# A change to a kernel

A Trainium2 kernel in raw Bass. Each change is traced through the code before it is run; then its result is given, and at the end why.

## The inputs

From the reference program:

~~~python
kernel_name = 'mk_sandwich_d1_jaxref_r8_b0f2b5'
~~~

The reference program's inputs, by name, type and shape:

~~~text
L0_attn_x: float32 [8, 256, 256]
L0_attn_Wq: float32 [256, 256]
L0_attn_Wk: float32 [256, 64]
L0_attn_Wv: float32 [256, 64]
L0_attn_Wo: float32 [256, 256]
L0_attn_b_out: float32 [256]
L0_ffn_w_router: float32 [8, 256]
L0_ffn_wg: float32 [8, 640, 256]
L0_ffn_wu: float32 [8, 640, 256]
L0_ffn_wd: float32 [8, 256, 640]
L0_ffn_sg: float32 [2, 640, 256]
L0_ffn_su: float32 [2, 640, 256]
L0_ffn_sd: float32 [2, 256, 640]
~~~

## The kernel

This version passes the check below. Parts that the changes do not touch are left out, as marked.

~~~python
from contextlib import ExitStack
import concourse.bass as bass
from concourse import mybir
F32 = mybir.dt.float32
F32R = mybir.dt.float32r
BF16 = mybir.dt.bfloat16
U32 = mybir.dt.uint32
ALU = mybir.AluOpType
ACT = mybir.ActivationFunctionType
AXX = mybir.AxisListType.X
P = 128
NB = 8
NT = 16
NG = 8
NE = 8
IC = 5
TG = 4
SUB = (2 * NT * P + NE * (P - 1)) // P
WIDE = (SUB - NE + 1) // 2
SLIM = SUB - 2 * WIDE
UNITS = [u for _, u in sorted([((2 * k + 1) / (2 * WIDE), (2 * k, 2)) for k in range(WIDE)] +
                              [((2 * j + 1) / (2 * SLIM), (2 * WIDE + j, 1)) for j in range(SLIM)])]
NK = len(UNITS)
DENSE = TG * IC
CHUNKS = [(0, c % IC, 1) for c in range(DENSE)]
for k in range(NK):
    CHUNKS += [(k + 1, m, 1) for m in range(IC)] if UNITS[k][1] == 2 else [(k + 1, 0, 2), (k + 1, 2, 2), (k + 1, 4, 1)]
LAST = len(CHUNKS)
CHUNKS += [(NK + 1, c % IC, 1) for c in range(DENSE)]
NC = len(CHUNKS)
AHEAD = 20000
PIECES = ((0, 2), (2, 4), (4, 5))
EPS = 1e-5
LEAD = 7
START = -24
LAGS = (8, 12)
LAG = 16
EARLY = 55
SOON = 16
SHARED = 8
WARM = {"mean": (12,), "f_qkv": (0, 0, 0, 34), "early": (14, 5, 4, 3, 3, 3, 3), "late": (6,)}
JOIN = 64
LAST4 = NT - 4
SCALE = 8 ** -0.5
NEVER = -1e30
FRONT = {"f_stats": -96, "f_dev": -93, "f_qkv": -78, "f_taken": -78, "f_rope": -74, "f_first": -69, "f_second": -67, "f_third":
# ... lines 47 to 51 left out
BACK = {"b_turn": 46, "b_turned": 45, "b_out": 53, "b_taken": 54, "b_dev": 55, "b_add": 57, "b_stats2": 61, "b_dev2": 63,
        "b_norm2": 66, "b_turn2": 70, "b_high": 69, "b_low": 68, "b_route": 75, "b_kept": 73}
ORDER = "x a 2 b d l s1 s0 m0 s2 w m1 v t V m2 m3 s3 T W"
PICKS = ((0, 14), (14, 2))
TAILS = (3, 2, 1, 2, 2, 3, 1, 1, 3, 3, 1, 2, 1, 3)
RANK, TOKEN, ROWS0 = 11, 17, 19.0
PICK = {3: [(0, 0)], 4: [(0, 1)], 5: [(0, 2), (0, 3), (0, 4)], 6: [(0, 5), (0, 6)], 7: [(0, 7), (0, 8)], 8: [(0, 9), (1, 0), (1,
        1)], 9: [(1, 2), (1, 3), (1, 4), (1, 5), (1, 6), (1, 7), (1, 8), (1, 9)]}
CHOOSE = {9: [0], 10: [1, 2, 3, 4, 5, 6, 7, 8], 12: [9, 10, 11, 12], 13: [13, 14], 14: [15], 15: [16, 17, 18, 19],
          17: [20, 21], 18: [22]}
def sequence(c):
    return CHUNKS[c][0]
def first_of(q):
    return [c[0] for c in CHUNKS].index(q)
def narrow(c):
    return DENSE <= c < LAST and UNITS[sequence(c) - 1][1] == 1
def wide_of(c):
    return 128 * CHUNKS[c][2] if narrow(c) else 256 if DENSE <= c < LAST else 512
def ends(c):
    return CHUNKS[c][1] + CHUNKS[c][2] == IC
def user(q, m):
    return max(c for c in range(NC) if CHUNKS[c][0] == q and CHUNKS[c][1] <= m < CHUNKS[c][1] + CHUNKS[c][2])
# ... lines 74 to 95 left out
def plan():
# ... lines 97 to 101 left out
    def sides(n):
        for b in range(NB):
            for stages, lag in (((FRONT0, FRONT1)[b] if b < 2 else FRONT, LAGS[b] if b < 2 else LAG), (BACK, 16)):
                for what, at in stages.items():
                    for T in range(2):
                        if n == max(32 * b + at + lag * T, 4 * START):
                            out.append((what, 2 * b + T))
                            if out[-1] == ("f_dev", 1):
                                out.append(("mean", 0))
# ... lines 111 to 165 left out
    for c in range(NC + 4):
# ... lines 167 to 191 left out
        if c < NC and not narrow(c):
            out.append(("hh", c))
        if c + 0.5 == ROWS0:
            out.append(("xt", 0))
        if rows and not narrow(c):
            out.append(("xt", sequence(c)))
        if 2 <= c < NC + 2:
            out.append(("down", c - 2))
            if LAST <= c - 2 < NC - 1 and ends(c - 2):
                tg = (c - 2 - LAST) // IC
                stats.extend(range(4 * tg, 4 * tg + 4))
        out.extend(("pick", p, k) for p, k in PICK.get(c, ()))
        out.extend(("choose", k) for k in CHOOSE.get(c, ()))
# ... lines 205 to 209 left out
            done = stats[:2]
            stats = stats[2:]
            out.extend(("o_stats", i) for i in done)
        elif c == NC + 1:
            for t in range(4):
                out.append(("last", LAST4 + t))
            out.extend(("finish", LAST4 + t) for t in range(4))
    return out
def banks(stages):
    use, after, lates, pair, count, ring, crossed = {}, {}, {}, {}, [0] * 8, [3, 4, 5, 6], 0
    for s in stages:
        if s[0] == "ring":
            ring = list(s[1])
        elif s[0] in ("mean", "f_qkv", "early", "late", "turn", "back", "b_turn", "b_out", "b_turn2", "b_route"):
            n = 2 if s[0] == "late" else 1
            b = min((b for b in ring if b + n - 1 in ring), key=lambda b: max(ring.index(b + m) for m in range(n)))
            wide = max(pair.get(b + m, 0) for m in range(n))
            for m in range(n):
                ring.remove(b + m)
                ring.append(b + m)
            if n == 2:
                lates[s[1]] = (b, count[b], count[b + 1], wide)
                pair[b] = pair[b + 1] = s[1] + 1
            else:
                count[b] += 1
                use[s] = (b, count[b])
                after[s] = wide
        elif s[0] == "up" and not DENSE <= s[1] < LAST:
            b = 2 * (s[1] % 2)
            for m in range(2):
                count[b + m] += 1
                use["up", s[1], m] = (b + m, count[b + m])
        elif s[0] == "up":
            b = s[1] % 4
            count[b] += 1
            use[s] = (b, count[b])
        elif s[0] in ("rank", "token", "xt", "cross"):
            b = 6 + crossed % 2
            crossed += 1
            count[b] += 1
            use[s] = (b, count[b])
        elif s[0] == "down" and CHUNKS[s[1]][1] == 0:
            for b in (4 + sequence(s[1]) % 2,) if DENSE <= s[1] < LAST else (4, 5):
                count[b] += 1
                use["down", s[1], b] = (b, count[b])
    return use, after, lates
class Waits:
    def __init__(self, eng):
        self.eng, self.known = eng, {}
    def wait_ge(self, sem, value):
        if value > self.known.get(sem, 0):
            self.eng.wait_ge(sem, value)
            self.known[sem] = value
def build(nc, x, xt, wqkv, wo, bout, wr, wsh, wa, wb, wc, rope, cf32, cbf, crf, out):
    ctx = ExitStack()
    with ctx:
        def sem(name):
            return ctx.enter_context(nc.semaphore(name))
        def sb(name, shape, dt, stack=ctx):
            return stack.enter_context(nc.sbuf_tensor(name, shape, dt))
        PS = ctx.enter_context(nc.psum_tensor("PS", [P, 4096], F32))
        def bank(b, lo=0, hi=512):
            return PS[:, 512 * b + lo:512 * b + hi]
        X1 = sb("X1", [P, NT, 256], F32)
        first = ExitStack()
        XT = sb("XT", [P, 2, NT * P], F32, first)
        first.close()
        XH = sb("XH", [P, 2, NT * P], F32R)
        XL = sb("XL", [P, 2, NT * P], F32R)
        RAW0 = sb("RAW0", [P, 3840], F32)
        BN = sb("BN", [P, 51, 6], F32)
        MV = sb("MV", [P, 51, 2], F32)
        VE = sb("VE", [P, 48], F32)
        RS = sb("RS", [P, 48], F32)
        mhalf = sb("mhalf", [P, 1], F32)
        CF = sb("CF", [P, 512], F32)
        identf = CF[:, 0:128]
        LT = CF[:, 128:192]
# ... lines 288 to 293 left out
        CR = sb("CR", [P, 256], BF16)
        ES = sb("ES", [P, NT, NE], F32)
        CMB = sb("CMB", [P, NT, NE], F32)
        WRF = sb("WRF", [P, 16], F32)
        WRX = sb("WRX", [P, 2, 2, 8], F32R)
        behind = ExitStack()
        CTX = sb("CTX", [P, 2, 2, 256], F32, behind)
        CTT = sb("CTT", [P, 2, 256], F32, behind)
        YY = sb("YY", [P, 2, 256], F32, behind)
        BO = sb("BO", [P, 256], F32, behind)
        WO = sb("WO", [P, 2, 256], F32, behind)
        BB = sb("BB", [1, 3, 256], BF16, behind)
        BR = sb("BR", [1, 2, 256], F32, behind)
        B3 = sb("B3", [P, 256], BF16, behind)
        ones3 = sb("ones3", [P, 128], BF16, behind)
        EW = sb("EW", [P, NT, 2 * NE], F32, behind)
# ... lines 310 to 313 left out
        def ab(name, shape, dt):
            return sb(name, shape, dt, att)
        QC = ab("QC", [P, 2, 32, 64], BF16)
        KC = ab("KC", [P, 2, NG, 2, 64], BF16)
        WQ = ab("WQ", [P, 2, 384], F32)
        ROPE = ab("ROPE", [P, 2, 16], F32)
        mean = ab("mean", [P, P], F32)
        RQ = ab("RQ", [P, 2, 384], F32)
        RA = ab("RA", [P, 2, 320], F32)
        RB = ab("RB", [P, 2, 320], F32)
        RR = ab("RR", [P, 2, 320], F32)
        RT = ab("RT", [P, 2, 320], F32)
        QT = ab("QT", [P, 3, 16, 256], BF16)
        KT = ab("KT", [P, 3, NG, 256], BF16)
        VZ = ab("VZ", [P, 4, 2, 4, 96], F32)
        YC = ab("YC", [P, 2, 256], F32)
        RC = ab("RC", [P, 2, 8], F32)
        NMT = ab("NMT", [48, 2, 256], BF16)
        NM = ab("NM", [P, 2, 2, 16], F32)
        NR = ab("NR", [P, 2, 16], F32)
        NBF = ab("NBF", [P, 2, 48], BF16)
        PF = ab("PF", [P, 3, 1536], F32)
        CB = ab("CB", [P, 166], BF16)
# ... lines 337 to 339 left out
        WH = [sb("WH0", [P, 3840], F32R)]
        WL = [sb("WL0", [P, 3840], F32R)]
        SS = sb("SS", [P, 2, 512], F32)
        HF = sb("HF", [P, 2, 512], F32)
        HH = sb("HH", [P, 4, 512], F32R)
        HL = sb("HL", [P, 4, 512], F32R)
        ACC = sb("ACC", [P, NT, 256], F32)
        early = ExitStack()
        RK = sb("RK", [P, 3, 1024], F32, early)
        E46 = sb("E46", [P, 2 * NT, SUB], BF16, early)
        OHV = sb("OHV", [P, 2 * NT, 2, SUB], BF16, early)
        ALO = sb("ALO", [P, 2 * NT, P], BF16, early)
        early.close()
        late = ExitStack()
        YG = sb("YG", [P, NT - 1, 2, 256], F32, late)
        late.close()
        RAW = [RAW0, RAW1]
        WH.append(sb("WH1", [P, 3840], F32R))
        WL.append(sb("WL1", [P, 3840], F32R))
        SG = sb("SG", [P, 3, 128], F32)
        SM = sb("SM", [P, 2, 16], F32)
        SELB = sb("SELB", [P, NT, NE], BF16)
        CNT = sb("CNT", [P, 8], F32)
        C64 = sb("C64", [P, 2, 8, 8], F32)
        NBK = sb("NBK", [P, 2, 8], F32)
        BASE = sb("BASE", [P, 2, 8], F32)
        CUM = sb("CUM", [P, 2, 8], F32)
        FST = sb("FST", [P, 2], F32)
        BACK1 = sb("BACK1", [P, 3, 8], F32)
        SL = sb("SL", [P, NT, NE], F32)
        EQ = sb("EQ", [P, NT, NE], F32)
        SAB = sb("SAB", [P, 2, NT], F32)
        SUMS = sb("SUMS", [P, NT], F32)
        WAB = sb("WAB", [P, 2, NT], F32)
        SIDX = sb("SIDX", [P, 2 * NT], U32)
        LOU = sb("LOU", [P, 2, 2 * NT], U32)
        LOF = sb("LOF", [P, 2, 2 * NT], F32)
        IDS = sb("IDS", [P, 2 * SUB], F32)
        XIDX = sb("XIDX", [P, SUB], U32)
        GE = sb("GE", [P, 2, NK, NE], F32)
        EB = sb("EB", [P, 2, NK], F32)
        WIDX = sb("WIDX", [P, NK], U32)
        XG = sb("XG", [P, 2, 2, 256], F32)
        XGH = sb("XGH", [P, 2, 512], F32R)
        XGL = sb("XGL", [P, 2, 512], F32R)
        YO = sb("YO", [P, 2, 2, 256], F32)
        XN2 = nc.dram_tensor("xn2", (NT * P, 256), F32, kind="Internal").ap()
        YS = nc.dram_tensor("ys", (SUB * P, 256), F32, kind="Internal").ap()
# ... lines 388 to 392 left out
        d_cf, d_wq, d_rp, d_cb, d_wo, d_bo, d_wr, d_cr, d_out = (
            sem(n) for n in ("d_cf", "d_wq", "d_rp", "d_cb", "d_wo", "d_bo", "d_wr", "d_cr", "d_out"))
        d_raw = [[sem(f"d_raw{r}{k}") for k in range(3)] for r in range(2)]
        d_sh = [sem(f"d_sh{k}") for k in range(3)]
        d_xn, d_xg, d_ys = ([sem(f"{n}{k}") for k in range(2)] for n in ("d_xn", "d_xg", "d_ys"))
        d_yg = [sem(f"d_yg{i}") for i in range(NT)]
        picked = [sem(f"picked{k}") for k in range(2)]
        dn4, l_acc, o_z = sem("dn4"), sem("l_acc"), sem("o_z")
        zero, bare = sem("zero"), sem("bare")
        wo_s, wo_c, d_b3 = sem("wo_s"), sem("wo_c"), sem("d_b3")
        f_st, f_mv, f_ve, f_rs = (sem(n) for n in ("f_st", "f_mv", "f_ve", "f_rs"))
        d_xt = [sem(f"d_xt{b}") for b in range(NB)]
        centred = sem("centred")
        b_y, b_ve, b_rs, b_x1 = (sem(n) for n in ("b_y", "b_ve", "b_rs", "b_x1"))
        c_st, c_mv, c_ve, c_rs, c_x2, c_xh, c_nb = (sem(n) for n in ("c_st", "c_mv", "c_ve", "c_rs", "c_x2", "c_xh", "c_nb"))
        o_st, o_mv, o_ve, o_rs, o_n, o_y = (sem(n) for n in ("o_st", "o_mv", "o_ve", "o_rs", "o_n", "o_y"))
# ... lines 409 to 414 left out
        wrs, w_hi, w_lo, h_hi, h_lo, dn, rt, x_hi, ymix = (
            sem(n) for n in ("wrs", "w_hi", "w_lo", "h_hi", "h_lo", "dn", "rt", "x_hi", "ymix"))
        silu, rs_, w_idx, lay = sem("silu"), sem("slots"), sem("w_idx"), sem("lay")
        stages = plan()
        use, after, lates = banks(stages)
        def parts_of(i):
            T = i % 2
            r = RQ[:, T, :]
            return (T, r, VZ[:, (i // 2) % 4, T, :, :].rearrange("p a (m x) -> p a m x", x=48), r[:, 320:384].rearrange("p (a m d) -> p a m d", m=2, d=8),
                    RR[:, i % 2, :].rearrange("p (h d) -> p h d", d=8),
                    RT[:, i % 2, :].rearrange("p (h d) -> p h d", d=8),
                    QC[:, T, :, :].rearrange("p h (s d) -> p h s d", d=8),
                    KC[:, T, :, :, :].rearrange("p h u (s d) -> p h u s d", d=8))
        def dense(c):
            return not DENSE <= c < LAST
        def both(c, src):
            n = wide_of(c)
            if narrow(c):
                o = src[:, 0:2 * n].rearrange("p (i m f) -> p i m f", m=2, f=128)
                return o[:, :, 0, :], o[:, :, 1, :]
            return src[:, 0:n], src[:, 512 - n:512]
        def raw_of(q):
            return (q + 1) % 2 if q else 0
        def gathered(k):
            return 16 * sum(UNITS[j][1] for j in range(k % 2, k + 1, 2))
        def mixed(e, c):
            if 0 <= c:
                b, k = use["up", c, 1] if dense(c) else use["up", c]
                e.wait_ge(free[b], k)
        def lowered(e, c):
            if c >= 0 and narrow(c):
                read(e, ("cross", c))
            elif c >= 0:
                e.wait_ge(h_lo, sum(not narrow(k) for k in range(c + 1)))
        def turned_in(e, i):
            e.wait_ge(d_q[i % 2], 16 * (i // 2 + 1))
            e.wait_ge(d_k[i % 2], 16 * (i // 2 + 1))
        def read(e, key):
            if key in use:
                b, k = use[key]
                e.wait_ge(free[b], k)
        def made(e, key):
            if key in use:
                b, k = use[key]
                e.wait_ge(full[b], k)
        block = ctx.enter_context(nc.Block())
        @block.tensor
        def _(eng):
            e = Waits(eng)
            def mm(o, l, r, start, stop=True):
                return eng.matmul(o, l, r, start=start, stop=stop, skip_group_check=True)
            def take(key):
                b, k = use[key]
                e.wait_ge(free[b], k - 1)
                e.wait_ge(n_m, after.get(key, 0))
                return b
            def half_turn(key, src, idn):
                c = take(key)
                for k in range(2):
                    t = eng.transpose(bank(c, 128 * k, 128 * k + 128), src[:, 128 * k:128 * k + 128], idn)
                t.then_inc(full[c], 1)
            def side(n, a, lo, hi):
                return KT[64 * a:64 * a + 64, n // 8 % 3, n % 8, lo:hi]
            def heads(n, a, lo, hi):
                g = n % 8
                return QT[64 * a:64 * a + 64, n // 8 % 3, 2 * g:2 * g + 2, lo:hi]
            def tops(k, c, a):
                for j in range(2):
                    at = 256 * j + 128 * a
                    t = mm(bank(c, at, at + 128), heads(k, a, 0, 128)[:, j, :], side(k, a, 0, 128), False)
                return t
            def corners(o):
                n = o.shape[1]
                for i in range(4):
                    own = slice(32 * i, 32 * i + 32)
                    mm(o[own, :, own], ident[own, own], corner[own, :].unsqueeze(1).broadcast_to([32, n, 32]), True, False)
            def early(k):
                turned_in(e, 2 * (k // 8))
                c = take(("early", k))
                corners(bank(c).rearrange("p (a t) -> p a t", a=4))
                if k < LEAD:
                    tops(k, c, 0).then_inc(top0, 1)
                    e.wait_ge(top0, k + 1)
                    tops(k, c, 1).then_inc(full[c], 1)
# ... lines 499 to 547 left out
            def up(c):
                q, ic, n = CHUNKS[c]
                hi, lo = WH[q % 2], WL[q % 2]
                if c < 2:
                    e.wait_ge(expd, 64)
                e.wait_ge(w_lo, IC * q + ic + n)
                if dense(c):
                    tg = (c if c < DENSE else c - LAST) // IC
# ... lines 556 to 594 left out
            def cross(c):
                mixed(e, c)
                b = take(("cross", c))
                for i in range(CHUNKS[c][2]):
                    t = eng.transpose(bank(b, 128 * i, 128 * i + 128), HF[:, c % 2, 128 * i:128 * i + 128], identf)
                t.then_inc(full[b], 1)
            def down(c):
                q, ic, n = CHUNKS[c]
                hi, lo = WH[q % 2], WL[q % 2]
                e.wait_ge(h_hi, c + 1)
                lowered(e, c)
                parts = n if narrow(c) else 4 if dense(c) else 2
                for k in range(parts):
                    b = 4 + k // 2 if dense(c) else 4 + q % 2
                    lies = 0 if narrow(c) else k % 2
                    at = 768 * (ic + k) + 512 if narrow(c) else 768 * ic + 512
                    begins = ic == 0 and (k == 0 if narrow(c) else lies == 0)
                    if begins:
                        take(("down", c, b))
                    o = bank(b, 256 * lies, 256 * lies + 256)
                    for m, (l, r) in enumerate(((HH, hi), (HH, lo), (HL, hi))):
                        t = mm(o, l[:, c % 4, 128 * k:128 * k + 128], r[:, at:at + 256], begins and m == 0, ends(c) and m == 2)
                    if c == NC - 1 and k % 2:
                        t.then_inc(dn4, 1)
                if c < NC - 1:
                    t.then_inc(dn, 1)
            def ranks():
                e.wait_ge(picked[0], 10)
                e.wait_ge(picked[1], 10)
                e.wait_ge(d_cr, 16)
                c = take(("rank", 0))
                mm(bank(c, 0, 128), CR[:, 0:128], SELB[:, :, :], True)
                for t in range(NT - 1):
                    mm(bank(c, 8 * t + 8, 128).rearrange("p (t e) -> p t e", e=8), CR[:, 128:256],
                       SELB[:, t, :].unsqueeze(1).broadcast_to([P, NT - 1 - t, NE]), False)
                for t in range(NT):
                    m = mm(bank(c, 128, 136), CR[:, 128:256], SELB[:, t, :], False)
                m.then_inc(full[c], 1)
            def tokens():
                e.wait_ge(rt, 20)
                c = take(("token", 0))
                for j in range(2 * NT):
                    m = mm(bank(c, 0, 2 * SUB), ALO[:, j, :], OHV[:, j, :, :].rearrange("p v s -> p (v s)"), j == 0, j == 2 * NT - 1)
                m.then_inc(full[c], 1)
            def turn_block(k):
                n = UNITS[k][1]
                e.wait_ge(d_xg[k % 2], gathered(k))
                c = take(("xt", k))
                for q in range(n):
                    for h in range(2):
                        at = 128 * n * h + 128 * q
                        t = eng.transpose(bank(c, at, at + 128), XG[:, k % 2, q, 128 * h:128 * h + 128], identf)
                t.then_inc(full[c], 1)
            def idle(s):
                counts = WARM[s[0]]
                for _ in range(counts[s[1]] if s[1] < len(counts) else 0):
                    mm(bank(7, 256, 384), mean[:, :], mean[:, :], True)
            for s in stages:
# ... lines 653 to 717 left out
                elif what == "up":
                    up(i)
                elif what == "cross":
                    cross(i)
                elif what == "down":
                    down(i)
                elif what == "ring" and s[1][0] == 6:
                    e.wait_ge(ev, 32)
                elif what == "rank":
                    ranks()
                elif what == "token":
                    tokens()
                elif what == "xt":
                    turn_block(i)
        @block.scalar
        def _(eng):
            e = Waits(eng)
            eng.dma_start(WQ[:, :, :], wqkv.rearrange("(k p) n -> p k n", p=P)).then_inc(d_wq, 16)
            def copy(o, i):
                return eng.activation(o, i, ACT.Copy)
            e.wait_ge(zero, 1)
            copy(YC[:, 0, 0:1], mean[:, 0:1])
            for s in stages:
# ... lines 741 to 745 left out
                if what == "f_taken":
# ... lines 747 to 749 left out
                    e.wait_ge(v_1, i - 1)
                    eng.activation(RQ[:, i % 2, :], bank(c, 0, 384), ACT.Copy, scale=RS[:, i:i + 1]).then_inc(free[c], 1)
                elif what == "k_first":
                    T, r, vb, v, R, Rt, Q, K = parts_of(i)
# ... lines 754 to 767 left out
                elif what == "k_twice":
                    T = i % 2
# ... lines 770 to 776 left out
                elif what == "exp":
                    e.wait_ge(scored, 2 * i + 2)
                    e.wait_ge(pv, i - 2)
                    eng.activation(PF[:, i % 3, :], PS[:, 0:1536], ACT.Exp, scale=SCALE).then_inc(expd, 1)
                elif what == "weighed":
                    h = i
# ... lines 783 to 795 left out
                elif what == "b_norm2":
                    e.wait_ge(c_nb, i + 1)
                    eng.activation(YY[:, i % 2, :], X1[:, i, :], ACT.Identity, bias=BN[:, 16 + i, 1:2], scale=RS[:, 32 + i:33 + i]).then_inc(c_x2, 1)
                elif what == "b_high":
                    made(e, ("b_turn2", i))
# ... lines 801 to 819 left out
                elif what == "up":
# ... lines 821 to 824 left out
                    ss = SS[:, i % 2, 0:n].rearrange("p (i f) -> p i f", f=128) if narrow(i) else SS[:, i % 2, 0:n]
                    eng.activation(ss, both(i, bank(b))[0], ACT.Silu).then_inc(free[b] if dense(i) else silu, 1)
                elif what == "hh":
                    n = wide_of(i)
# ... lines 829 to 843 left out
                    n = UNITS[q][1]
                    b, k = use["down", first_of(q + 1), 4 + sequence(i) % 2]
                    e.wait_ge(dn, i + 1)
                    if q >= 2:
                        e.wait_ge(d_ys[q % 2], 16 * (q // 2))
                    copy(YO[:, q % 2, 0:n, :].rearrange("p q d -> p (q d)"), bank(b, 0, 256 * n)).then_inc(free[b], 1)
                elif what == "pick" and s[2] == 1:
                    t0, n = PICKS[i]
                    e.wait_ge(picked[i], 1)
                    es = ES[:, t0:t0 + n, :].rearrange("p t e -> p (t e)")
                    eng.activation(es, es, ACT.Exp, scale=-1.0).then_inc(picked[i], 1)
        @block.vector
        def _(eng):
# ... lines 857 to 864 left out
            def normed(o, src, i):
                return eng.tensor_scalar(o, src, MV[:, i, 0:1], RS[:, i:i + 1], ALU.subtract, ALU.mult)
            def rope_part(i):
                T, r, vb, v, R, Rt, Q, K = parts_of(i)
                qk = r[:, 0:320].rearrange("p (h x d) -> p h x d", x=2, d=4)
                C = ROPE[:, T, 0:8].unsqueeze(1).broadcast_to([P, 40, 8])
                S = ROPE[:, T, 8:16].unsqueeze(1).broadcast_to([P, 40, 8]).rearrange("p h (x d) -> p h x d", d=4)
                rb = RB[:, T, :].rearrange("p (h x d) -> p h x d", x=2, d=4)
                read(e, ("f_qkv", i))
                e.wait_ge(d_rp, 16)
                eng.tensor_tensor(RA[:, T, :].rearrange("p (h d) -> p h d", d=8), r[:, 0:320].rearrange("p (h d) -> p h d", d=8), C, ALU.mult)
                eng.tensor_tensor(rb[:, :, 0, :], qk[:, :, 1, :], S[:, :, 0, :], ALU.mult)
                eng.tensor_tensor(rb[:, :, 1, :], qk[:, :, 0, :], S[:, :, 1, :], ALU.mult).then_inc(r_a, 1)
            def first(i):
                T, r, vb, v, R, Rt, Q, K = parts_of(i)
                e.wait_ge(r_a, i + 1)
                eng.tensor_tensor(RR[:, T, :], RA[:, T, :], RB[:, T, :], ALU.add).then_inc(r_r, 1)
                e.wait_ge(r_r, i + 1)
                e.wait_ge(zero, 4)
                if i >= SOON:
                    e.wait_ge(d_q[T], 16 * (i // 2))
                    eng.tensor_copy(Q[:, :, 0:3, :], R[:, 0:32, :].unsqueeze(2).broadcast_to([P, 32, 3, 8])).then_inc(q_1, 1)
            def second(i):
                T, r, vb, v, R, Rt, Q, K = parts_of(i)
                e.wait_ge(q_1, i + 1)
                eng.tensor_tensor(Rt[:, 0:32, :], R[:, 0:32, :], Q[:, :, 0, :], ALU.subtract).then_inc(q_2, 1)
                e.wait_ge(k_1, i + 1)
                eng.tensor_tensor(Rt[:, 32:40, :], R[:, 32:40, :], K[:, :, 0, 1, :], ALU.subtract).then_inc(k_2, 1)
            def third(i):
                T, r, vb, v, R, Rt, Q, K = parts_of(i)
                e.wait_ge(q_2, i + 1)
                if i >= SOON:
                    eng.tensor_copy(Q[:, :, 3:5, :], Rt[:, 0:32, :].unsqueeze(2).broadcast_to([P, 32, 2, 8])).then_inc(q_3, 1)
                e.wait_ge(q_3, i + 1)
                eng.tensor_tensor(Q[:, :, 5, :], Rt[:, 0:32, :], Q[:, :, 3, :], ALU.subtract).then_inc(q_4, 1)
            def fourth(i):
                T, r, vb, v, R, Rt, Q, K = parts_of(i)
                e.wait_ge(k_3, i + 1)
                eng.tensor_tensor(K[:, :, 0, 0, :], Rt[:, 32:40, :], K[:, :, 0, 2, :], ALU.subtract).then_inc(k_5, 1)
# ... lines 904 to 916 left out
            def divide(k):
                b, a = k // 4, k % 4
                c = use["back", k][0]
                src = bank(c, 0, 256).rearrange("p (t h x) -> p t h x", t=2, x=16)
                made(e, ("back", k))
                read(e, ("back", k - 1))
                eng.reciprocal(RC[:, :, :], src[:, :, :, 8]).then_inc(sums, 1)
                made(e, ("b_turn", 2 * b - 3))
                e.wait_ge(sums, k + 1)
                eng.tensor_tensor(CTX[:, b % 2, :, 64 * a:64 * a + 64].rearrange("p t (h d) -> p t h d", d=8), src[:, :, :, 0:8],
                                  RC[:, :, :].unsqueeze(3).broadcast_to([P, 2, 8, 8]), ALU.mult).then_inc(free[c], 1)
            def prepare(k):
                if k < 3:
# ... lines 930 to 932 left out
                    e.wait_ge(wo_s, 2 * k + 1)
                    eng.bn_aggr(MV[:, 48 + k, :], BN[:, 48 + k, :]).then_inc(wo_s, 1)
                    e.wait_ge(wo_s, 2 * k + 2)
                    eng.tensor_scalar(src[:, :], src[:, :], MV[:, 48 + k, 0:1], None, ALU.subtract, ALU.bypass).then_inc(wo_c, 1)
                elif k == 3:
                    e.wait_ge(wo_c, 3)
# ... lines 939 to 986 left out
            def places():
                te = "p (t e) -> p t e"
                c, n = use["rank", 0]
                rank = bank(c, 0, 128).rearrange(te, e=8)
                eng.scalar_tensor_tensor(out=CUM[:, :, :], in0=BASE[:, :, :], scalar=1.0 / 256, in1=NBK[:, :, :], op0=ALU.mult, op1=ALU.add).then_inc(lay, 1)
                eng.tensor_scalar(BACK1[:, 0, :], NBK[:, 0, :], 256.0, None, ALU.mult, ALU.bypass)
                eng.tensor_scalar(BACK1[:, 1, :], BASE[:, 1, :], 0.5, None, ALU.mult, ALU.bypass).then_inc(lay, 1)
                eng.tensor_tensor(SL[:, :, :], rank, BASE[:, 0, :].unsqueeze(1).broadcast_to([P, NT, NE]), ALU.add)
                e.wait_ge(lay, 3)
# ... lines 996 to 1098 left out
            def up(c):
# ... lines 1100 to 1103 left out
                else:
                    e.wait_ge(silu, c - DENSE + 1)
                e.wait_ge(full[b], k)
                e.wait_ge(h_hi, c - 1)
                lowered(e, c - 2)
                hf, ss = HF[:, c % 2, 0:n], SS[:, c % 2, 0:n]
                if narrow(c):
                    hf, ss = (a.rearrange("p (i f) -> p i f", f=128) for a in (hf, ss))
                eng.tensor_tensor(hf, ss, both(c, bank(b))[1], ALU.mult).then_inc(free[b], 1)
            def combine(c):
                tg = (c if c < DENSE else c - LAST) // IC
                e.wait_ge(dn, c + 1)
                for q in (2, 3, 0, 1) if c == DENSE - 1 else range(4):
# ... lines 1117 to 1121 left out
                    else:
                        e.wait_ge(ymix, 2 * i + 2)
                        t = eng.tensor_tensor(ACC[:, i, :], o, ACC[:, i, :], ALU.add)
                    if q % 2:
                        t.then_inc(free[b], 1)
            def mix(i):
                tg, q = i // 4, i % 4
                b, k = use["down", IC * tg, 4 + q // 2]
                e.wait_ge(free[b], k)
                e.wait_ge(rt, 23)
                e.wait_ge(d_yg[i], 32)
                for k in range(2):
                    e.wait_ge(ymix, 2 * i + k)
                    eng.scalar_tensor_tensor(out=ACC[:, i, :], in0=YG[:, i % (NT - 1), k, :], scalar=WAB[:, k, i:i + 1], in1=ACC[:, i, :],
                                             op0=ALU.mult, op1=ALU.add).then_inc(ymix, 1)
            for s in stages:
                what, i = s[0], s[1]
# ... lines 1139 to 1143 left out
                elif what == "f_stats":
                    e.wait_ge(d_x[i // 2], 16)
                    eng.bn_stats(BN[:, i, :], X1[:, i, :]).then_inc(f_st, 1)
                elif what == "f_dev":
                    e.wait_ge(f_st, i + 1)
                    eng.bn_aggr(MV[:, i, :], BN[:, i, :]).then_inc(f_mv, 1)
                elif what == "f_rope":
                    rope_part(i)
# ... lines 1152 to 1165 left out
                elif what == "b_add":
                    e.wait_ge(b_rs, i + 1)
                    e.wait_ge(b_y, i + 1)
                    eng.scalar_tensor_tensor(out=X1[:, i, :], in0=YY[:, i % 2, :], scalar=RS[:, 16 + i:17 + i], in1=X1[:, i, :],
                                             op0=ALU.mult, op1=ALU.add).then_inc(b_x1, 1)
                elif what == "b_stats2":
                    e.wait_ge(b_x1, i + 1)
                    eng.bn_stats(BN[:, 32 + i, :], X1[:, i, :]).then_inc(c_st, 1)
                elif what == "b_dev2":
                    e.wait_ge(c_st, i + 1)
                    eng.bn_aggr(MV[:, 32 + i, :], BN[:, 32 + i, :]).then_inc(c_mv, 1)
                elif what == "b_low":
                    c, k = use["b_turn2", i]
# ... lines 1179 to 1183 left out
                elif what == "split":
                    q, m = s[1], s[2]
                    c = slice(768 * m, 768 * m + 768)
                    e.wait_ge(w_hi, IC * q + m + 1)
                    eng.tensor_tensor(WL[q % 2][:, c], RAW[raw_of(q)][:, c], WH[q % 2][:, c].bitcast(F32), ALU.subtract).then_inc(w_lo, 1)
                elif what == "pick" and s[2] != 1:
# ... lines 1190 to 1214 left out
                elif what == "o_stats":
                    q = i % 4
                    b, k = use["down", LAST + IC * (i // 4), 4 + q // 2]
                    e.wait_ge(free[b], k)
                    eng.bn_stats(BN[:, i, :], ACC[:, i, :]).then_inc(o_st, 1)
                    e.wait_ge(o_st, i + 1)
                    eng.bn_aggr(MV[:, i, :], BN[:, i, :]).then_inc(o_mv, 1)
                elif what == "last":
                    t = i - LAST4
                    b = use["down", NC - IC, 4 + t // 2][0]
                    if t % 2 == 0:
                        e.wait_ge(dn4, t // 2 + 1)
                        for u in range(2):
                            e.wait_ge(ymix, 2 * (i + u) + 2)
                            eng.tensor_tensor(ACC[:, i + u, :], bank(b, 256 * u, 256 * u + 256), ACC[:, i + u, :], ALU.add).then_inc(l_acc, 1)
                    e.wait_ge(l_acc, t + 1)
                    eng.bn_stats(BN[:, i, :], ACC[:, i, :]).then_inc(o_st, 1)
                    e.wait_ge(o_st, i + 1)
                    eng.bn_aggr(MV[:, i, :], BN[:, i, :]).then_inc(o_mv, 1)
                    if i >= NT - 2:
                        e.wait_ge(o_mv, i + 1)
                        eng.tensor_scalar(ACC[:, i, :], ACC[:, i, :], MV[:, i, 0:1], None, ALU.subtract, ALU.bypass).then_inc(l_acc, 1)
                elif what == "finish":
                    e.wait_ge(o_rs, i + 1)
                    if i < NT - 2:
                        normed(ACC[:, i, :], ACC[:, i, :], i).then_inc(o_n, 1)
                    else:
                        e.wait_ge(l_acc, i - NT + 7)
                        eng.scalar_tensor_tensor(out=X1[:, i, :], in0=ACC[:, i, :], scalar=RS[:, i:i + 1], in1=X1[:, i, :],
                                                 op0=ALU.mult, op1=ALU.add).then_inc(o_z, 1)
        @block.gpsimd
        def _(eng):
            e = Waits(eng)
            eng.memset(mean[:, :], 1.0 / 256).then_inc(zero, 1)
# ... lines 1249 to 1259 left out
            def deviation(i, ve, rs, k):
                eng.tensor_scalar(VE[:, i:i + 1], MV[:, i, 1:2], EPS, None, ALU.add, ALU.bypass).then_inc(ve, 1)
                e.wait_ge(ve, k + 1)
                eng.tensor_tensor(RS[:, i:i + 1], VE[:, i:i + 1], mhalf[:, :], ALU.pow).then_inc(rs, 1)
            def neg(m, part):
                src = NM[:, m % 2, :, :].rearrange("p t (i a) -> p t a i", a=2)
# ... lines 1266 to 1282 left out
            def weights(q, k):
                lo, hi = PIECES[k]
                e.wait_ge(w_idx, 1)
                if q == 2:
                    made(e, ("token", 0))
                else:
                    e.wait_ge(w_lo, IC * (q - 2 if q > 2 else 0) + hi)
                eng.indirect_dma_start(RAW[raw_of(q)][:, 768 * lo:768 * hi], None, (wa, wb, wc)[k],
                                       bass.IndirectOffsetOnAxis(ap=WIDX[:, q - 1:q], axis=0)).then_inc(d_raw[q % 2][k], 16)
            def block_rows(k):
                e.wait_ge(rt, 21)
                for t in range(2):
                    e.wait_ge(d_xn[t], 16 * NT // 2)
                if k >= 2:
                    made(e, ("xt", k - 2))
                u, n = UNITS[k]
                for q in range(n):
                    eng.indirect_dma_start(XG[:, k % 2, q, :], None, XN2,
                                           bass.IndirectOffsetOnAxis(ap=XIDX[:, u + q:u + q + 1], axis=0)).then_inc(d_xg[k % 2], 16)
            def results(i):
                e.wait_ge(d_ys[0], 16 * ((NK + 1) // 2))
                e.wait_ge(d_ys[1], 16 * (NK // 2))
                e.wait_ge(dn, LAST)
                if i == NT - 1:
                    e.wait_ge(ymix, 2)
                for k in range(2):
                    eng.indirect_dma_start(YG[:, i % (NT - 1), k, :], None, YS,
                                           bass.IndirectOffsetOnAxis(ap=SIDX[:, NT * k + i:NT * k + i + 1], axis=0)).then_inc(d_yg[i], 16)
            def causal(n):
                e.wait_ge(expd, n + 1)
                for o in (PF[:, n % 3, 0:1024].rearrange("p (h t) -> p h t", t=256)[:, :, 0:128],
                          PF[:, n % 3, 1024:1536].rearrange("p (h t) -> p h t", t=128)):
                    eng.affine_select(out=o, in_=o, pattern=[[0, 4], [1, 128]], base=0, channel_multiplier=-1,
                                      compare_op=ALU.is_ge, fill=0.0).then_inc(zeroed, 1)
            for s in stages:
# ... lines 1318 to 1331 left out
                elif what == "b_dev":
                    read(e, ("b_out", i))
                    eng.tensor_scalar(VE[:, 16 + i:17 + i], BN[:, 16 + i, 0:1], 1.0 / 256, EPS, ALU.mult, ALU.add).then_inc(b_ve, 1)
                    e.wait_ge(b_ve, i + 1)
                    eng.tensor_tensor(RS[:, 16 + i:17 + i], VE[:, 16 + i:17 + i], mhalf[:, :], ALU.pow).then_inc(b_rs, 1)
                elif what == "b_dev2":
                    e.wait_ge(c_mv, i + 1)
                    deviation(32 + i, c_ve, c_rs, i)
                    e.wait_ge(c_rs, i + 1)
                    eng.tensor_scalar(BN[:, 16 + i, 1:2], MV[:, 32 + i, 0:1], RS[:, 32 + i:33 + i], -1.0, ALU.mult, ALU.mult).then_inc(c_nb, 1)
                elif s == ("choose", 13):
                    for k in range(3):
# ... lines 1344 to 1355 left out
                        results(t)
                elif what == "mix" and i < NT - 3:
                    results(i + 3)
                elif what in ("o_stats", "last"):
                    e.wait_ge(o_mv, i + 1)
                    deviation(i, o_ve, o_rs, i)
                elif what == "finish" and i < NT - 2:
                    e.wait_ge(o_n, i + 1)
                    eng.tensor_tensor(X1[:, i, :], X1[:, i, :], ACC[:, i, :], ALU.add).then_inc(o_y, 1)
        @block.sync
        def _(eng):
            e = Waits(eng)
            def load_x(b):
                eng.dma_start(X1[:, 2 * b:2 * b + 2, :],
                              x[256 * b:256 * b + 256, :].rearrange("(t p) d -> p t d", p=P)).then_inc(d_x[b], 16)
            def load_xt(b):
                eng.dma_start(XT[:, :, 256 * b:256 * b + 256],
                              xt[:, 256 * b:256 * b + 256].rearrange("(k p) t -> p k t", p=P)).then_inc(d_xt[b], 16)
# ... lines 1374 to 1380 left out
            def constants():
                eng.dma_start(CF[:, :], cf32).then_inc(d_cf, 16)
                eng.dma_start(WO[:, :, :], wo.rearrange("(k p) n -> p k n", p=P)).then_inc(d_wo, 16)
                eng.dma_start(BO[:, :], bout).then_inc(d_bo, 16)
                eng.dma_start(WRF[:, :], wr).then_inc(d_wr, 16)
                eng.dma_start(CR[:, :].bitcast(mybir.dt.uint16), crf).then_inc(d_cr, 16)
            def shared(j, q, k):
                lo, hi = PIECES[k]
                if q:
                    e.wait_ge(w_lo, IC * (NK - 1) + hi)
                eng.dma_start(RAW[raw_of(q)][:, 768 * lo:768 * hi], wsh[j, :, 768 * lo:768 * hi]).then_inc(d_sh[k], 16)
            for s in stages:
# ... lines 1393 to 1429 left out
                    b, k = use["down", first_of(q + 1), 4 + sequence(i) % 2]
                    e.wait_ge(free[b], k)
                    eng.dma_start(YS[P * u:P * (u + n), :].rearrange("(q p) d -> p q d", p=P), YO[:, q % 2, 0:n, :]).then_inc(d_ys[q % 2], 16)
                elif what == "split" and i == NK - 1 and s[2] == 4:
                    for k in range(3):
                        shared(1, NK + 1, k)
                elif what == "finish":
                    if i < NT - 2:
                        e.wait_ge(o_y, i + 1)
                    else:
                        e.wait_ge(o_z, i - NT + 3)
                    eng.dma_start(out[128 * i:128 * i + 128, :], X1[:, i, :]).then_inc(d_out, 16)
            eng.wait_ge(d_out, 16 * NT)
def _constants():
    import numpy as np
    inv = np.float32(1.0) / np.float32([1.0, 10.0, 100.0, 1000.0])
    ang = (np.arange(256, dtype=np.float32)[:, None] * inv[None, :]).astype(np.float32).astype(np.float64)
    c, s = np.cos(ang), np.sin(ang)
    rope = np.concatenate([c, c, -s, s], 1).astype(np.float32)
    rope = np.ascontiguousarray(rope.reshape(2, 128, 16).transpose(1, 0, 2))
    cf = np.zeros((128, 512), np.float32)
    cf[:, :128] = np.eye(128)
    cf[:, 128:192] = np.tril(np.ones((8, 8)), -1).reshape(1, 64)
    cf[:, 192:320] = np.arange(128)
    cf[:, 320] = np.arange(128)
    cf[:, 321:353] = np.tile(np.arange(16), 2)
    cf[:, 425:433] = 256 * np.arange(8) + 128
    cf[:, 433:441] = 256 * np.arange(8)
    cf[:, 441:441 + NK] = np.float32([u + n - 1 for u, n in UNITS]) / 2
    cf[:, 441 + NK:441 + 2 * NK] = np.float32([u + n - 1 for u, n in UNITS])
    cf[:, 361:425] = 256 * np.tril(np.ones((8, 8)), -1).reshape(1, 64)
    own = np.arange(128)[:, None] // 32
    j = np.arange(1, 4)[None, :]
    cb = np.concatenate([np.eye(128), np.tile(np.triu(np.full((32, 32), NEVER), 1), (4, 1)), own < j, np.where(own == j, NEVER, 0)], 1)
    cr = np.concatenate([np.triu(np.ones((128, 128)), 1), np.ones((128, 128))], 1)
    def bits(a):
        return (np.ascontiguousarray(a.astype(np.float32)).view(np.uint32) >> 16).astype(np.uint16)
    return rope, cf, bits(cb), bits(cr)
def kernel(L0_attn_x, L0_attn_Wq, L0_attn_Wk, L0_attn_Wv, L0_attn_Wo, L0_attn_b_out, L0_ffn_w_router,
# ... lines 1469 to 1498 left out
    for name, a in data.items():
        a = np.ascontiguousarray(a)
        arrays["in_" + name] = a
        args.append(nc.dram_tensor("in_" + name, a.shape, mybir.dt.from_np(a.dtype), kind="ExternalInput").ap())
    args.append(nc.dram_tensor("out_0", (2048, 256), F32, kind="ExternalOutput").ap())
# ... lines 1504 to 1507 left out
~~~

## The check

Each version is built for the chip and then run in the instruction-level simulator with its race detector on. The run must end, and the outputs must be finite and agree with the reference within bounds. A version can fail by a data race, a semaphore race, a deadlock, NaN or inf, wrong values, a read of memory that it has not written, or a refusal by the build. The simulator fills memory that was never written with NaN and refuses most reads of bytes that still belong to an earlier tile.

## Change 1, to the kernel above

~~~diff
--- before.py
+++ after.py
@@ -195,7 +195,9 @@
             out.append(("xt", 0))
         if rows and not narrow(c):
             out.append(("xt", sequence(c)))
-        if 2 <= c < NC + 2:
+        if c == NC:
+            out.append(("ends", 0))
+        elif 2 <= c < NC:
             out.append(("down", c - 2))
             if LAST <= c - 2 < NC - 1 and ends(c - 2):
                 tg = (c - 2 - LAST) // IC
@@ -213,7 +215,9 @@
         elif c == NC + 1:
             for t in range(4):
                 out.append(("last", LAST4 + t))
-            out.extend(("finish", LAST4 + t) for t in range(4))
+                if t:
+                    out.append(("scale", LAST4 + t - 1))
+            out.extend(("finish", i) for i in (LAST4, LAST4 + 1, NT - 1, LAST4 + 2))
     return out
 def banks(stages):
     use, after, lates, pair, count, ring, crossed = {}, {}, {}, {}, [0] * 8, [3, 4, 5, 6], 0
@@ -398,6 +402,7 @@
         d_yg = [sem(f"d_yg{i}") for i in range(NT)]
         picked = [sem(f"picked{k}") for k in range(2)]
         dn4, l_acc, o_z = sem("dn4"), sem("l_acc"), sem("o_z")
+        l_nb, l_n = sem("l_nb"), sem("l_n")
         zero, bare = sem("zero"), sem("bare")
         wo_s, wo_c, d_b3 = sem("wo_s"), sem("wo_c"), sem("d_b3")
         f_st, f_mv, f_ve, f_rs = (sem(n) for n in ("f_st", "f_mv", "f_ve", "f_rs"))
@@ -598,13 +603,13 @@
                 for i in range(CHUNKS[c][2]):
                     t = eng.transpose(bank(b, 128 * i, 128 * i + 128), HF[:, c % 2, 128 * i:128 * i + 128], identf)
                 t.then_inc(full[b], 1)
-            def down(c):
+            def down(c, tiles=None):
                 q, ic, n = CHUNKS[c]
                 hi, lo = WH[q % 2], WL[q % 2]
                 e.wait_ge(h_hi, c + 1)
                 lowered(e, c)
                 parts = n if narrow(c) else 4 if dense(c) else 2
-                for k in range(parts):
+                for k in range(parts) if tiles is None else tiles:
                     b = 4 + k // 2 if dense(c) else 4 + q % 2
                     lies = 0 if narrow(c) else k % 2
                     at = 768 * (ic + k) + 512 if narrow(c) else 768 * ic + 512
@@ -614,9 +619,9 @@
                     o = bank(b, 256 * lies, 256 * lies + 256)
                     for m, (l, r) in enumerate(((HH, hi), (HH, lo), (HL, hi))):
                         t = mm(o, l[:, c % 4, 128 * k:128 * k + 128], r[:, at:at + 256], begins and m == 0, ends(c) and m == 2)
-                    if c == NC - 1 and k % 2:
+                    if c == NC - 1:
                         t.then_inc(dn4, 1)
-                if c < NC - 1:
+                if c < NC - 1 and k == parts - 1:
                     t.then_inc(dn, 1)
             def ranks():
                 e.wait_ge(picked[0], 10)
@@ -721,6 +726,12 @@
                     cross(i)
                 elif what == "down":
                     down(i)
+                elif what == "ends":
+                    down(NC - 2, (0, 1))
+                    down(NC - 1, (0, 1))
+                    for t in (2, 3):
+                        down(NC - 2, (t,))
+                        down(NC - 1, (t,))
                 elif what == "ring" and s[1][0] == 6:
                     e.wait_ge(ev, 32)
                 elif what == "rank":
@@ -847,6 +858,12 @@
                     if q >= 2:
                         e.wait_ge(d_ys[q % 2], 16 * (q // 2))
                     copy(YO[:, q % 2, 0:n, :].rearrange("p q d -> p (q d)"), bank(b, 0, 256 * n)).then_inc(free[b], 1)
+                elif what == "scale":
+                    e.wait_ge(l_nb, i - LAST4 + 1)
+                    eng.activation(ACC[:, i, :], ACC[:, i, :], ACT.Identity, bias=VE[:, i:i + 1], scale=RS[:, i:i + 1]).then_inc(l_n, 1)
+                elif what == "finish" and i == NT - 1:
+                    e.wait_ge(o_z, 3)
+                    eng.dma_start(out[128 * i:128 * i + 128, :], X1[:, i, :]).then_inc(d_out, 16)
                 elif what == "pick" and s[2] == 1:
                     t0, n = PICKS[i]
                     e.wait_ge(picked[i], 1)
@@ -1222,24 +1239,29 @@
                 elif what == "last":
                     t = i - LAST4
                     b = use["down", NC - IC, 4 + t // 2][0]
-                    if t % 2 == 0:
-                        e.wait_ge(dn4, t // 2 + 1)
-                        for u in range(2):
-                            e.wait_ge(ymix, 2 * (i + u) + 2)
-                            eng.tensor_tensor(ACC[:, i + u, :], bank(b, 256 * u, 256 * u + 256), ACC[:, i + u, :], ALU.add).then_inc(l_acc, 1)
+                    e.wait_ge(dn4, t + 1)
+                    e.wait_ge(ymix, 2 * i + 2)
+                    eng.tensor_tensor(ACC[:, i, :], bank(b, 256 * (t % 2), 256 * (t % 2) + 256), ACC[:, i, :], ALU.add).then_inc(l_acc, 1)
                     e.wait_ge(l_acc, t + 1)
                     eng.bn_stats(BN[:, i, :], ACC[:, i, :]).then_inc(o_st, 1)
                     e.wait_ge(o_st, i + 1)
                     eng.bn_aggr(MV[:, i, :], BN[:, i, :]).then_inc(o_mv, 1)
-                    if i >= NT - 2:
+                    if i == NT - 1:
                         e.wait_ge(o_mv, i + 1)
                         eng.tensor_scalar(ACC[:, i, :], ACC[:, i, :], MV[:, i, 0:1], None, ALU.subtract, ALU.bypass).then_inc(l_acc, 1)
+                elif what == "scale":
+                    e.wait_ge(o_rs, i + 1)
+                    eng.tensor_scalar(VE[:, i:i + 1], MV[:, i, 0:1], RS[:, i:i + 1], -1.0, ALU.mult, ALU.mult).then_inc(l_nb, 1)
                 elif what == "finish":
-                    e.wait_ge(o_rs, i + 1)
-                    if i < NT - 2:
+                    if i < LAST4:
+                        e.wait_ge(o_rs, i + 1)
                         normed(ACC[:, i, :], ACC[:, i, :], i).then_inc(o_n, 1)
+                    elif i < NT - 1:
+                        e.wait_ge(l_n, i - LAST4 + 1)
+                        eng.tensor_tensor(X1[:, i, :], X1[:, i, :], ACC[:, i, :], ALU.add).then_inc(o_z, 1)
                     else:
-                        e.wait_ge(l_acc, i - NT + 7)
+                        e.wait_ge(o_rs, NT)
+                        e.wait_ge(l_acc, 5)
                         eng.scalar_tensor_tensor(out=X1[:, i, :], in0=ACC[:, i, :], scalar=RS[:, i:i + 1], in1=X1[:, i, :],
                                                  op0=ALU.mult, op1=ALU.add).then_inc(o_z, 1)
         @block.gpsimd
@@ -1359,7 +1381,7 @@
                 elif what in ("o_stats", "last"):
                     e.wait_ge(o_mv, i + 1)
                     deviation(i, o_ve, o_rs, i)
-                elif what == "finish" and i < NT - 2:
+                elif what == "finish" and i < LAST4:
                     e.wait_ge(o_n, i + 1)
                     eng.tensor_tensor(X1[:, i, :], X1[:, i, :], ACC[:, i, :], ALU.add).then_inc(o_y, 1)
         @block.sync
@@ -1433,11 +1455,11 @@
                 elif what == "split" and i == NK - 1 and s[2] == 4:
                     for k in range(3):
                         shared(1, NK + 1, k)
-                elif what == "finish":
-                    if i < NT - 2:
+                elif what == "finish" and i < NT - 1:
+                    if i < LAST4:
                         e.wait_ge(o_y, i + 1)
                     else:
-                        e.wait_ge(o_z, i - NT + 3)
+                        e.wait_ge(o_z, 4 if i == NT - 2 else i - LAST4 + 1)
                     eng.dma_start(out[128 * i:128 * i + 128, :], X1[:, i, :]).then_inc(d_out, 16)
             eng.wait_ge(d_out, 16 * NT)
 def _constants():
~~~

### Trace

1. The diff, hunk by hunk.
- plan: at c == NC the stage ("ends", 0) replaces "down" for NC-2, and no "down" for NC-1 is emitted at NC+1.
- plan tail: "scale" stages for tiles 12, 13, 14, and finish order 12, 13, 15, 14.
- New semaphores l_nb and l_n.
- Tensor down(c, tiles): a subset of tiles; dn4 per tile; dn only at the last tile. "ends" runs NC-2 and NC-1 over PSUM banks 4 and 5.
- Scalar: "scale" rewrites ACC[:, i] with bias VE and scale RS; the output DMA for tile 15.
- Vector: "last" per tile, "scale" writes VE, "finish" adds into X1.
- GpSimd: finish only below LAST4. Sync: new o_z values, tile 15 skipped.

2. Does banks() lose an entry through the missing "down" stages? It counts a "down" only where `CHUNKS[s[1]][1] == 0`. The final group is NC-5 to NC-1 with m = 0 to 4. NC-5 is emitted at c = NC-3 and NC-3 at c = NC-1, both inside `2 <= c < NC`. NC-2 and NC-1 have m = 3 and 4, so the key ("down", NC-5, 4 or 5) remains. The o_stats list also keeps its last contribution, NC-6, emitted at c = NC-4.

3. Does dn still reach its old total? NC-2 runs with (0, 1), (2,), (3,). The test `k == parts - 1` with parts = 4 is true only for k = 3, so dn rises once, to NC-1. Printed dn waits are c+1 in combine, LAST in results and i+1 for sparse units. The tail of the sparse part (LAST-1) comes before, so none of these needs NC-1's work. The choice of chunks for combine is left out (its call lies in unseen vector lines); its body is only partly printed.

4. Do accumulations survive the interleave? `begins` needs ic == 0, so neither chunk sets start; all six matmuls of each tile add to the bits set by NC-5 to NC-3. Each tile gets three for NC-2 before three for NC-1, in TensorE order. Weights were awaited by up(NC-1) through w_lo, and h_hi is awaited as NC-1 and NC. The numbers in PSUM are right once the writes land.

5. PE order in "ends", with dn4:
- NC-2 tiles 0 and 1, bank 4.
- NC-1 tile 0, bank 4 columns 0:256, `t.then_inc(dn4, 1)` gives 1.
- NC-1 tile 1, bank 4 columns 256:512, three matmuls, gives 2.
- NC-2 tile 2, then NC-1 tile 2, bank 5 columns 0:256, gives 3.
- NC-2 tile 3, then NC-1 tile 3, bank 5 columns 256:512, gives 4.

6. Is the vector read ordered against the rest of the bank? For t = 0, `e.wait_ge(dn4, t + 1)` passes at 1, and the tensor_tensor reads `bank(b, 0, 256)` with b = 4. The queued tile 1 matmuls write bank 4 on all 128 partitions, columns 256:512. Nothing on TensorE waits for the read. The other wait, ymix ≥ 26, concerns the earlier mixing and says nothing about tile 1. The bytes are disjoint but the bank and all four quadrants are the same. The Trainium skill (page "PSUM — Partial Sum Buffer") states that two engines in one bank and quadrant at once raise PSUM_COLLISION even at disjoint columns, and that semaphores must guard by bank rather than address.

7. Could some other wait close it? The removed lines were `if c == NC - 1 and k % 2` and `if t % 2 == 0: e.wait_ge(dn4, t // 2 + 1)`: dn4 rose only after both tiles of a bank. Both are gone. For t = 2 the exposure is longer: dn4 = 3 releases the read of bank 5 while six matmuls for tile 3 in bank 5 are still to run. Tiles 1 and 3 are read at dn4 = 2 and 4, when their bank is complete. Thus t = 0 and t = 2 are unordered with writes in their own bank.

8. Is the t = 2 overlap likely in time? Before it the vector runs last 13 and scale 12, the latter waiting for o_rs from GpSimd. That can delay the read past tile 3's matmuls, but that would be luck and not an order. At t = 0 the vector may be idle at dn4, so its read would meet tile 1's three 256-column matmuls. The step leaves a real bank conflict.

9. VE reuse: does the bias overwrite a value still in use? GpSimd writes VE[:, i], waits o_ve, and raises VE to the power into RS with o_rs. Vector waits o_rs ≥ i+1 before writing VE[:, i], so the pow read is complete. MV was written before o_mv, on which GpSimd waited. Closed by `e.wait_ge(o_rs, i + 1)`.

10. Scalar "scale": ACC[:, 12] is written with l_acc 1, read by bn_stats with o_st, both awaited by vector before l_nb rises to 1. The in-place activation follows `e.wait_ge(l_nb, i - LAST4 + 1)`. Bias and scale are [P, 1] SBUF pointers, legal for ScalarE. The result is x·rs − mean·rs, the normalisation.

11. Finish: l_n 1, 2, 3 serve tiles 12, 13, 14. The vector adds give o_z 1 and 2, tile 15 gives 3, tile 14 gives 4. Sync waits 1, 2, 4; scalar waits 3 before its DMA. l_acc reaches 4 in "last" and 5 by tile 15's subtraction, matching `e.wait_ge(l_acc, 5)`. All d_out increments total 16·16, the one final wait. No cycle appears: scale 14 follows last 15 on vector, and finish 14 comes after scalar's scale 14. Scalar waits for tile 15's o_z only after issuing scale 14, in stage order.

12. Weighing: values, counts and stage order hold. The fault that stands is the read of bank 4 after dn4 = 1, and of bank 5 after dn4 = 3, beside unordered TensorE writes to the same bank. The values would be right if only bytes were compared, which leaves some chance of a pass. The forecast is a reported PSUM bank conflict in the final tiles.

Verdict before the run: it fails with a data race (chance of passing: 30 in 100).

### Result

The version failed with a data race.

~~~text
PsumBankConflict: PSUM bank conflict (core 0): DVE READ(PS) and the earlier PE WRITE(PS) both use PSUM bank 4, partitions 0-31, and nothing orders them: the earlier instruction is PE instruction #5237 and engine DVE is only synchronized with PE instructions through #5234.
Prior Instruction I-6613 :  PE Matmult out=[dt.float32@PS_set+2304:[[4096, 128], [1, 256]]] in=[dt.float32r@WH0_set+3584:[[3840, 128], [1, 256]], dt.float32r@HL_set+128:[[2048, 128], [1, 128]]] start_tensor_calc=False stop_tensor_calc=True tile_size=(128, 128) tile_position=(0, 0)  update:S[dn4]++1
Current Instruction I-10751 : DVE TensorTensor wait:S[dn4]>=1 out=[dt.float32@ACC_set+3072:[[4096, 128], [1, 256]]] in=[dt.float32@PS_set+2048:[[4096, 128], [1, 256]], dt.float32@ACC_set+3072:[[4096, 128], [1, 256]]] op=AluOpType.add  update:S[l_acc]++1
~~~

## Trying a fix

Step 6 found this fault. The DVE read waits for dn4 >= 1, which covers PE only through #5234. PE #5237, tile 1's last matmul, writes PS+2304 in bank 4 beside the read at PS+2048. Step 7 shows the same slip at t = 2 in bank 5.

~~~diff
--- before.py
+++ after.py
@@ -1240,5 +1240,5 @@
                     t = i - LAST4
                     b = use["down", NC - IC, 4 + t // 2][0]
-                    e.wait_ge(dn4, t + 1)
+                    e.wait_ge(dn4, 2 * (t // 2) + 2)
                     e.wait_ge(ymix, 2 * i + 2)
                     eng.tensor_tensor(ACC[:, i, :], bank(b, 256 * (t % 2), 256 * (t % 2) + 256), ACC[:, i, :], ALU.add).then_inc(l_acc, 1)
~~~

The waits become 2, 2, 4 and 4. TensorE raises dn4 to 2 after its last write to bank 4 and to 4 after its last write to bank 5, so both banks are quiet when read. No matmul waits for these reads, so no cycle arises. The remaining risk is a second fault in the new scale and finish stages; their counts in steps 9 to 11 hold, so a pass is expected. Chance of passing: 90 in 100.

The patched version passed the check.

The run confirms that waits of 2, 2, 4 and 4 pass the check; the patched version was not run on a chip. The patch cures the fault: each read follows the last write to its bank. It gives up the overlap of tile 12's add with tile 13's matmuls and of tile 14's with tile 15's, so the separate release of each tile is gone. The run did not test the waits on bank 4 and bank 5 apart.

## Why change 1 failed

The rule that decides the case comes from the message and from the Trainium skill's page on PSUM: guard by bank × quadrant, since disjoint columns do not help. Before the change, `if c == NC - 1 and k % 2` and `e.wait_ge(dn4, t // 2 + 1)` held each read until both halves were written. A chip would be harmed whenever the two accesses overlap: the page measured collision errors and wrong reads for a TensorE write against a VectorE read.

The trace in hindsight. The forecast was right. Step 6 decided it, with step 7 showing that the two removed lines were the bank-wide guard; step 5 gives the matmul order that the message bears out. The failing run settles the bank 4 pair. The same exposure on bank 5 at dn4 = 3, with six matmuls left, was not run to a report; the patched version has neither, since each bank is complete before its first read. Step 3 leaned on the partly printed combine and said so; the patched version keeps the finish chain of steps 9 to 11.

To carry over. When a completion count is split so that a reader starts after part of a PSUM bank is written, check that no later TensorE write to the same bank and quadrants remains unordered, even at disjoint columns.
